# A change to a kernel

A Trainium2 kernel in raw Bass. Each change is traced through the code before it is run; then its result is given, and at the end why.

## The inputs

The reference program's inputs, by name, type and shape:

~~~text
x: float32 [8, 512, 320]
ctx_2048: float32 [8, 1601, 512]
fside_Bx4x4_0: float32 [8, 4, 4]
L0_xattn_w_q: float32 [320, 320]
L0_xattn_w_k: float32 [512, 320]
L0_xattn_w_v: float32 [512, 320]
L0_xattn_w_k_ip: float32 [512, 320]
L0_xattn_w_v_ip: float32 [512, 320]
L0_xattn_w_out: float32 [320, 320]
L0_xattn_b_out: float32 [320]
~~~

## The kernel

This version passes the check below. Parts that the changes do not touch are left out, as marked.

~~~python
import numpy as np
import concourse.bass as bass
from concourse import mybir
from contextlib import ExitStack
FP32 = mybir.dt.float32
BF16 = mybir.dt.bfloat16
ALU = mybir.AluOpType
ACT = mybir.ActivationFunctionType
AX = mybir.AxisListType
B, S, D, C = 8, 512, 320, 512
HEADS, DH = 20, 16
TOKENS = 1601
IPT = 8
TEXT = TOKENS - IPT
KEYS = 1600
GH = 4
NG = HEADS // GH
GR = GH * DH
CT = C // 128
QT = S // 128
FULL = KEYS // 128
TAIL = KEYS - FULL * 128
TAILV = TEXT - FULL * 128
KT = FULL + 1
HALF = KEYS // 2
CHUNK = HALF // 2
QHALF = S // 2
VW = DH + 1
PARTS = 3
K_BLOCKS = (0, 0, 0, 1, 1, 2)
Q_BLOCKS = (0, 1, 2, 0, 1, 0)
STACK = len(K_BLOCKS) * DH
ROWS = STACK + PARTS
SLOTS = (0, 1, 2, 3, 2)
EXPS = FULL * GH + GH // 2
UNITS = GH * QT * 2
SCALE = float(DH) ** -0.5
NEG = -10000.0
GRID_W, GRID_H = 32, 16
def work_plan(first, last):
    plan = {}
    def k_pieces(group, tiles):
        for n, kt in enumerate(tiles):
            plan[at[0], kt] = ("K", group, n // 2, n % 2)
    at = [0]
    plan[0, 0], plan[0, 1] = ("V", FULL - 1), ("V", FULL)
    k_pieces(2, (2, 3, 4, 5))
    plan[0, 6], plan[0, 7] = ("Q", 2), ("IP", 2)
    if not first:
        for t in range(QT):
            plan[0, 8 + t] = ("OUT", t)
    at = [1]
    k_pieces(3, (0, 2, 4, 6))
    plan[1, 7], plan[1, 9] = ("Q", 3), ("IP", 3)
    at = [2]
    k_pieces(4, (0, 1, 2, 3))
    plan[2, 4], plan[2, 5] = ("Q", 4), ("IP", 4)
    plan[2, 7], plan[2, 9] = ("WA",), ("WB",)
    at = [3]
    if not last:
        k_pieces(5, (0, 1, 2, 3))
        plan[3, 4], plan[3, 5] = ("Q", 5), ("IP", 5)
        k_pieces(6, (6, 7, 8, 9))
        plan[3, 10], plan[3, 12] = ("Q", 6), ("IP", 6)
    plan[4, 0], plan[4, 1] = ("TA",), ("TB",)
    if not last:
        for t in range(FULL - 1):
            plan[4, 2 + t] = ("V", t)
    return plan
NEG_AT = 11
def work_order(first, last):
    plan, order = work_plan(first, last), {}
    for g in range(NG):
        for kt in range(KT):
            if kt == NEG_AT and not (last and g == NG - 1):
                order["NEG", g + 1] = len(order)
            piece = plan.get((g, kt))
            if piece is not None and (piece[0] != "K" or piece[3] == 0):
                order[piece[:3] if piece[0] == "K" else piece] = len(order)
    return order
PRO = [("KIP",), ("VIP",)] + [p for g in (0, 1) for p in (("K", g, 0), ("K", g, 1), ("Q", g), ("IP", g))]
PRO += [("V", t) for t in range(FULL - 1)] + [("NEG", 0)]
PRO_ORDER = {p: n for n, p in enumerate(PRO)}
FIRST_WORK = len(work_order(True, False))
LOOP_WORK = len(work_order(False, False))
def units_at(g, kt):
    if g == 3:
        return (1, 1, 1, 1) if 2 <= kt <= 9 else (0, 0, 0, 0)
    if kt < 10:
        return (1, 0, 1, 1)
    return (1, 0, 1, 0) if kt == 10 else (0, 0, 0, 0)
def exps_of(kt):
    return range(GH) if kt < FULL else range(GH // 2)
def cross_attention(nc, x, x_t, ctx_t, ctx_ip_t, boxes, grid, own_rows, ident, w_q, w_k, w_v, w_k_ip, w_v_ip,
                    w_out, b_out, out):
    scratch_k = nc.dram_tensor("scratch_k", (NG, PARTS, GR, KEYS), BF16, kind="Internal").ap()
    scratch_q = nc.dram_tensor("scratch_q", (NG, PARTS, GR, S), BF16, kind="Internal").ap()
    scratch_r = nc.dram_tensor("scratch_r", (GH, S), FP32, kind="Internal").ap()
    ctx = ExitStack()
    with ctx:
        def sb(name, shape, dt=FP32):
            return ctx.enter_context(nc.sbuf_tensor(name, shape, dt))
        def sem(name):
            return ctx.enter_context(nc.semaphore(name))
# ... lines 105 to 126 left out
        q_stack = sb("q_stack", [128, 4, GH, S], BF16)
# ... lines 128 to 134 left out
        neg_rows = sb("neg_rows", [PARTS * UNITS // 2, 128], BF16)
# ... lines 136 to 146 left out
        s_ip = sb("s_ip", [128, QT, HEADS * IPT])
# ... lines 148 to 154 left out
        exp_bank = ctx.enter_context(nc.psum_tensor("exp_bank", [128, 2, 512], FP32))
        max_bank = ctx.enter_context(nc.psum_tensor("max_bank", [128, 4, 512], FP32))
        pv_bank = ctx.enter_context(nc.psum_tensor("pv_bank", [128, 512], FP32))
        work_bank = ctx.enter_context(nc.psum_tensor("work_bank", [128, 512], FP32))
# ... lines 159 to 179 left out
        neg_loaded = sem("neg_loaded")
# ... lines 181 to 189 left out
        ip_step = sem("ip_step")
# ... lines 191 to 193 left out
        work_full = sem("work_full")
        work_empty = sem("work_empty")
        out_stored = [sem(f"out_stored{i}") for i in range(2)]
        def work_number(b, piece, first, last):
            local = work_order(first, last)[piece]
            if first:
                return len(PRO) + local
            return b * LOOP_WORK + (len(PRO) + FIRST_WORK - LOOP_WORK + local)
        def batches(eng, body):
            body(0, True, False)
            with eng.Fori(1, B - 1) as b:
                body(b, False, False)
            body(B - 1, False, True)
        block = ctx.enter_context(nc.Block())
        @block.sync
        def _(sp):
            def store_k(b, g):
                sp.wait_ge(k_split, (b * NG + g) * 2 + 2)
                for half in range(2):
                    sp.dma_start(scratch_k[g % NG, :, :, half * HALF:(half + 1) * HALF].rearrange("a r n -> r a n"),
                                 k_parts[half * GR:(half + 1) * GR, :, :]).then_inc(k_stored, 16)
            def store_q(b, g):
                sp.wait_ge(q_step, (b * NG + g) * 4 + 4)
                for half in range(2):
                    sp.dma_start(scratch_q[g % NG, :, :, half * QHALF:(half + 1) * QHALF].rearrange("a r n -> r a n"),
                                 q_parts[half * GR:(half + 1) * GR, :, :]).then_inc(q_stored, 16)
            def slot_free(b, g, early_batch):
                if g == 4:
                    sp.wait_ge(scores_ready, (b * NG + g - 1) * EXPS)
                elif g == 2:
                    if not early_batch:
                        sp.wait_ge(scores_ready, (b * NG + g - 2) * EXPS)
                elif not early_batch:
                    sp.wait_ge(scores_ready, (b * NG + g - NG + 1) * EXPS)
            def load_k(b, g):
                sp.wait_ge(k_stored, (b * NG + g + 1) * 32)
                for n, part in enumerate(K_BLOCKS):
                    sp.dma_start(k_stack[n * DH:(n + 1) * DH, SLOTS[g % NG], :, :],
                                 scratch_k[g % NG, part].rearrange("(h i) n -> i h n", i=DH))\
                      .then_inc(stack_loaded[g % NG], 16)
            def load_q(b, g):
                sp.wait_ge(q_stored, (b * NG + g + 1) * 32)
                for n, part in enumerate(Q_BLOCKS):
                    sp.dma_start(q_stack[n * DH:(n + 1) * DH, SLOTS[g % NG], :, :],
                                 scratch_q[g % NG, part].rearrange("(h i) n -> i h n", i=DH))\
                      .then_inc(stack_loaded[g % NG], 16)
            def stack_group(b, g, early_batch):
                store_k(b, g)
                slot_free(b, g, early_batch)
                load_k(b, g)
                store_q(b, g)
                load_q(b, g)
            def load_batch(b):
                for c in range(CT):
                    sp.dma_start(ctxt[:, c, :], ctx_t[b, c * 128:(c + 1) * 128, :]).then_inc(ctx_loaded, 16)
                sp.dma_start(xt[:, 0:2, :], x_t[b, 0:256, :].rearrange("(c p) n -> p c n", p=128)).then_inc(x_loaded, 16)
                sp.dma_start(xt[0:64, 2, :], x_t[b, 256:D, :]).then_inc(x_loaded, 16)
            def negative_rows(group_no, g, number):
                sp.wait_ge(work_empty, number + 1)
                sp.dma_start(q_stack[STACK:ROWS, SLOTS[g % NG], :, :], neg_rows[:, :]).then_inc(neg_loaded, 16)
            def normalise(group_no, g, out_done):
                sp.wait_ge(o_read, group_no + 1)
                sp.dma_start(sums[:, :], o_sum[DH:128:32, :]).then_inc(sums_loaded, 16)
                sp.wait_ge(recips_ready, group_no + 1)
                sp.dma_start(scratch_r.rearrange("h (c n) -> (h c) n", n=GH * S // 128), recips[:, :])\
                  .then_inc(recips_stored, 16)
                sp.wait_ge(recips_stored, (group_no + 1) * 16)
                sp.dma_start(r_wide[:, :], scratch_r.unsqueeze(1).to_broadcast([GH, 32, S])).then_inc(r_wide_loaded, 16)
                sp.wait_ge(o_scaled, group_no + 1)
                if out_done is not None:
                    sp.wait_ge(work_full, out_done + 1)
                for h in range(GH):
                    row = (g % 2) * GR + h * DH
                    sp.dma_start(o_t[row:row + DH, g // 2, :], o_sum[h * 32:h * 32 + DH, :]).then_inc(o_packed, 16)
            def store_out(b, t, number):
                sp.wait_ge(work_empty, number + 1)
                sp.dma_start(out[b, t * 128:(t + 1) * 128, :], out_sb[:, t % 2, :]).then_inc(out_stored[t % 2], 16)
            sp.dma_start(ctx_ip, ctx_ip_t.rearrange("(c p) n -> p c n", p=128)).then_inc(weights_ip_loaded, 16)
            sp.dma_start(wk_ip, w_k_ip.rearrange("(c p) n -> p c n", p=128)).then_inc(weights_ip_loaded, 16)
            sp.dma_start(wv_ip, w_v_ip.rearrange("(c p) n -> p c n", p=128)).then_inc(weights_ip_loaded, 16)
            sp.dma_start(wk[:, :, :], w_k.rearrange("(c p) n -> p c n", p=128)).then_inc(weights_loaded, 16)
            load_batch(0)
            sp.dma_start(wq[:, 0:2, :], w_q[0:256, :].rearrange("(c p) n -> p c n", p=128)).then_inc(weights_loaded, 16)
            sp.dma_start(wq[0:64, 2, :], w_q[256:D, :]).then_inc(weights_loaded, 16)
            sp.dma_start(wv[:, :, :], w_v.rearrange("(c p) n -> p c n", p=128)).then_inc(weights_loaded, 16)
            sp.dma_start(wout[:, 0:2, :], w_out[0:256, :].rearrange("(c p) n -> p c n", p=128)).then_inc(weights_loaded, 16)
            sp.dma_start(wout[0:64, 2, :], w_out[256:D, :]).then_inc(weights_loaded, 16)
            sp.dma_start(wout[96:97, 2, :], b_out.unsqueeze(0)).then_inc(weights_loaded, 16)
            stack_group(0, 0, True)
            stack_group(0, 1, True)
            negative_rows(0, 0, PRO_ORDER["NEG", 0])
            def body(b, first, last):
                number = lambda piece: work_number(b, piece, first, last)
                for g in range(NG):
                    group_no = b * NG + g
                    if g == 0 and not first:
                        sp.dma_start(xres[:, :, :], x[b - 1].rearrange("(t p) d -> p t d", p=128))\
                          .then_inc(residual_loaded, 16)
                    if g or not first:
                        normalise(group_no - 1, (g - 1) % NG, number(("OUT", QT - 1)) if g == 1 and not first else None)
                    if g < 2:
                        stack_group(b, g + 2, first)
                    elif g == 2:
                        store_k(b, 4)
                        store_q(b, 4)
                        if not last:
                            sp.wait_ge(work_full, number(("Q", 4)) + 1)
                            load_batch(b + 1)
                    elif g == 3:
                        slot_free(b, 4, first)
                        load_k(b, 4)
                        load_q(b, 4)
                        if not last:
                            stack_group(b, 5, False)
                            stack_group(b, 6, False)
                    if g == 0 and not first:
                        for t in range(QT):
                            store_out(b - 1, t, number(("OUT", t)))
                    if not (last and g == NG - 1):
                        negative_rows(group_no + 1, g + 1, number(("NEG", g + 1)))
            batches(sp, body)
            end = len(PRO) + FIRST_WORK + (B - 2) * LOOP_WORK + len(work_order(False, True))
            sp.dma_start(xres[:, :, :], x[B - 1].rearrange("(t p) d -> p t d", p=128)).then_inc(residual_loaded, 16)
            normalise(B * NG - 1, NG - 1, None)
            for t in range(QT):
                store_out(B - 1, t, end + t)
            for i in range(2):
                sp.wait_ge(out_stored[i], B * QT // 2 * 16)
        @block.tensor
        def _(pe):
            def bank_free(number):
                if number is not None:
                    pe.wait_ge(work_empty, number)
            def k_piece(g, c, ct_range, number):
                for ct in ct_range:
                    for half in range(2):
                        keys = half * HALF + c * CHUNK
                        last = nc.tensor.matmul(work_bank[half * GR:(half + 1) * GR, 0:CHUNK],
                                                wk[:, ct, (g % NG) * GR:(g % NG + 1) * GR], ctxt[:, ct, keys:keys + CHUNK],
                                                start=(ct == 0), stop=(ct == CT - 1))
                if ct_range[-1] == CT - 1:
                    last.then_inc(work_full, 1)
            def q_piece(g, number):
                for ct, rows in enumerate((128, 128, 64)):
                    for half in range(2):
                        last = nc.tensor.matmul(work_bank[half * GR:(half + 1) * GR, 0:QHALF],
                                                wq[0:rows, ct, (g % NG) * GR:(g % NG + 1) * GR],
                                                xt[0:rows, ct, half * QHALF:(half + 1) * QHALF],
                                                start=(ct == 0), stop=(ct == 2))
                last.then_inc(work_full, 1)
            def ip_piece(g, q_number, kip_count):
                pe.wait_ge(work_empty, q_number + 1)
                pe.wait_ge(kip_ready, kip_count)
                for n in range(2):
                    last = nc.tensor.matmul(work_bank[:, n * 64:(n + 1) * 64], q_full[:, n * 128:(n + 1) * 128],
                                            kip_own[:, g % NG, :, :].rearrange("p h t -> p (h t)"), start=True, stop=True)
                last.then_inc(work_full, 1)
            def v_piece(t):
                if t < FULL:
                    for ct in range(CT):
                        last = nc.tensor.matmul(work_bank[:, 0:D], ctxt[:, ct, t * 128:(t + 1) * 128], wv[:, ct, :],
                                                start=(ct == 0), stop=(ct == CT - 1))
                else:
                    for ct in range(CT):
                        for odd in range(2):
                            last = nc.tensor.matmul(work_bank[odd * TAIL:odd * TAIL + TAILV, 0:D],
                                                    ctxt[:, ct, FULL * 128:TEXT], wv[:, ct, :],
                                                    start=(ct == 0), stop=(ct == CT - 1))
                last.then_inc(work_full, 1)
            def out_piece(t):
                for k, rows in enumerate((128, 128, 97, 128)):
                    last = nc.tensor.matmul(work_bank[:, 0:D], o_t[0:rows, k, t * 128:(t + 1) * 128], wout[0:rows, k, :],
                                            start=(k == 0), stop=(k == 3))
                last.then_inc(work_full, 1)
            def negative_piece(group_no):
                pe.wait_ge(neg_step, group_no * 5 + 5)
                nc.tensor.transpose(work_bank[:, :].bitcast(BF16)[:, 0:128],
                                    neg_parts[:, :, :].rearrange("p a m -> p (a m)"), ident_b[:, :]).then_inc(work_full, 1)
            def work(b, piece, first, last, kt, g):
                number = lambda p: work_number(b, p, first, last)
# ... lines 374 to 412 left out
            def max_unit(group_no, g, u, first_group):
                h, t, half = u // (2 * QT), u // 2 % QT, u % 2
                if not (first_group and u < 2):
                    pe.wait_ge(max_taken, group_no * UNITS + u - 1)
                slot = SLOTS[g % NG]
                for c in range(2):
                    keys = half * HALF + c * CHUNK
                    last = nc.tensor.matmul(max_bank[:, (u % 2) * 2 + c, 0:CHUNK],
                                            q_stack[0:STACK, slot, h, t * 128:(t + 1) * 128],
                                            k_stack[0:STACK, slot, h, keys:keys + CHUNK], start=True, stop=True)
                last.then_inc(max_scores, 1)
            def exp_tile(group_no, g, kt, j, first_group):
                n, slot = kt * GH + j, SLOTS[g]
                if not (first_group and n < 2):
                    pe.wait_ge(probs_ready, group_no * EXPS + n - 1)
                if kt < FULL:
                    last = nc.tensor.matmul(exp_bank[:, n % 2, :], k_stack[0:ROWS, slot, j, kt * 128:(kt + 1) * 128],
                                            q_stack[0:ROWS, slot, j, :], start=True, stop=True)
                else:
                    for odd in range(2):
                        h = 2 * j + odd
                        last = nc.tensor.matmul(exp_bank[odd * TAIL:(odd + 1) * TAIL, n % 2, :],
                                                k_stack[0:ROWS, slot, h, FULL * 128:KEYS], q_stack[0:ROWS, slot, h, :],
                                                start=True, stop=True)
                last.then_inc(scores_ready, 1)
            def pv_tile(group_no, g, kt):
                pe.wait_ge(probs_ready, group_no * EXPS + kt * GH + len(exps_of(kt)))
                if kt == 0:
                    pe.wait_ge(o_read, group_no)
                for h in range(GH):
                    head = g * GH + h
                    p = probs[:, kt % 2, h, :] if kt < FULL else probs_tail[:, h // 2, :]
                    last = nc.tensor.matmul(pv_bank[h * 32:h * 32 + VW, :], v_ones[:, kt, head * VW:(head + 1) * VW], p,
                                            start=(kt == 0), stop=(kt == FULL))
                last.then_inc(pv_done, 1)
# ... lines 448 to 487 left out
            def body(b, first, last):
                plan = work_plan(first, last)
                for g in range(NG):
                    group_no = b * NG + g
                    units = iter(range(UNITS))
                    def next_units(n):
                        for _ in range(n):
                            u = next(units)
                            if u == 0:
                                nb = b + 1 if g < NG - 1 else b + 2
                                pe.wait_ge(stack_loaded[(g + 1) % NG], nb * 192)
                            max_unit(group_no + 1, g + 1, u, False)
                    pe.wait_ge(neg_loaded, (group_no + 1) * 16)
                    for kt in range(KT):
                        places = (0,) * 4 if last and g == NG - 1 else units_at(g, kt)
                        tiles = list(exps_of(kt))
                        for j in tiles[:2]:
                            exp_tile(group_no, g, kt, j, first and g == 0)
                        next_units(places[0])
                        if kt:
                            pv_tile(group_no, g, kt - 1)
                        elif g or not first:
                            pv_tile(group_no - 1, (g - 1) % NG, FULL)
                        next_units(places[1])
                        if kt == NEG_AT and not (last and g == NG - 1):
                            pe.wait_ge(work_empty, work_number(b, ("NEG", g + 1), first, last))
                            negative_piece(group_no + 1)
                        for j in tiles[2:]:
                            exp_tile(group_no, g, kt, j, first and g == 0)
                        next_units(places[2])
                        if (g, kt) in plan:
                            work(b, plan[g, kt], first, last, kt, g)
                        next_units(places[3])
# ... lines 521 to 524 left out
            for t in range(QT):
                pe.wait_ge(work_empty, end + t)
                out_piece(t)
        @block.scalar
        def _(act):
            def copy(dst, src):
                return nc.scalar.activation(dst, src, ACT.Copy)
            def k_first_part(b, g, c, number):
                act.wait_ge(work_full, number + 1)
                if c == 0:
                    act.wait_ge(k_stored, (b * NG + g) * 32)
                copy(k_parts[:, 0, c * CHUNK:(c + 1) * CHUNK], work_bank[:, 0:CHUNK]).then_inc(k_high, 1)
            def q_copy(b, g, number):
                act.wait_ge(work_full, number + 1)
                act.wait_ge(q_step, (b * NG + g) * 4)
                copy(q_full[:, :], work_bank[:, 0:QHALF]).then_inc(work_empty, 1)
            def v_copy(b, t, number, reused):
                act.wait_ge(work_full, number + 1)
                if reused:
                    act.wait_ge(pv_done, (b * NG - 1) * KT + t + 1)
                v = v_ones[:, t, :].rearrange("p (h d) -> p h d", d=VW)
                w = work_bank[:, 0:D].rearrange("p (h d) -> p h d", d=DH)
                if t < FULL:
                    copy(v[:, :, 0:DH], w[:, :, :]).then_inc(work_empty, 1)
                else:
                    copy(v[0:TAILV, 0:HEADS:2, 0:DH], w[0:TAILV, 0:HEADS:2, :])
                    copy(v[TAIL:TAIL + TAILV, 1:HEADS:2, 0:DH], w[TAIL:TAIL + TAILV, 1:HEADS:2, :]).then_inc(work_empty, 1)
            def negative_copy(group_no, number, first_group):
                act.wait_ge(work_full, number + 1)
                if not first_group:
                    act.wait_ge(neg_loaded, group_no * 16)
                copy(neg_rows[:, :], work_bank[:, :].bitcast(BF16)[0:PARTS * UNITS // 2, 0:128]).then_inc(work_empty, 1)
            def exp_tile(group_no, kt, j, first_group):
                n = kt * GH + j
                act.wait_ge(scores_ready, group_no * EXPS + n + 1)
                if j == 0:
                    if kt == FULL:
                        if not first_group:
                            act.wait_ge(pv_done, group_no * KT)
                    elif kt >= 2:
                        act.wait_ge(pv_done, group_no * KT + kt - 1)
                    elif not first_group:
                        act.wait_ge(pv_done, group_no * KT + kt - 2)
                dst = probs[:, kt % 2, j, :] if kt < FULL else probs_tail[:, j, :]
                nc.scalar.activation(dst, exp_bank[:, n % 2, :], ACT.Exp, scale=SCALE).then_inc(probs_ready, 1)
            def o_copy(group_no):
                act.wait_ge(pv_done, (group_no + 1) * KT)
                act.wait_ge(o_packed, group_no * 64)
                copy(o_sum[:, :], pv_bank[:, :]).then_inc(o_read, 1)
            act.wait_ge(work_full, 1)
            copy(kip[:, :, :].rearrange("p g n -> p (g n)"), work_bank[:, 0:D]).then_inc(work_empty, 1)
            act.wait_ge(work_full, 2)
            copy(vip[:, 0:2, :].rearrange("p m n -> p (m n)"), work_bank[:, 0:128])
            copy(vip[0:64, 2, :], work_bank[0:64, 128:192]).then_inc(work_empty, 1)
            for g in range(2):
                for c in range(2):
                    k_first_part(0, g, c, PRO_ORDER["K", g, c])
                q_copy(0, g, PRO_ORDER["Q", g])
            act.wait_ge(cleared, 8)
            for t in range(FULL - 1):
                v_copy(0, t, PRO_ORDER["V", t], False)
            negative_copy(0, PRO_ORDER["NEG", 0], True)
            def body(b, first, last):
                plan = work_plan(first, last)
                for g in range(NG):
                    group_no = b * NG + g
                    for kt in range(KT):
                        tiles = list(exps_of(kt))
                        for j in tiles[:2]:
                            exp_tile(group_no, kt, j, first and g == 0)
                        if kt == 0 and (g or not first):
                            o_copy(group_no - 1)
                        if kt == NEG_AT and not (last and g == NG - 1):
                            negative_copy(group_no + 1, work_number(b, ("NEG", g + 1), first, last), False)
                        for j in tiles[2:]:
                            exp_tile(group_no, kt, j, first and g == 0)
                        if (g, kt) == (2, 7):
                            act.wait_ge(ip_step, b * 5 + 3)
                            nc.scalar.activation(s_ip[:, :, :], s_ip[:, :, :], ACT.Exp).then_inc(ip_exp, 1)
                        piece = plan.get((g, kt))
                        if piece is None:
                            continue
                        kind = piece[0]
                        if kind == "K":
                            if piece[3] == 1:
                                k_first_part(b, piece[1], piece[2], work_number(b, piece[:3], first, last))
                            continue
                        number = work_number(b, piece, first, last)
                        if kind == "Q":
                            q_copy(b, piece[1], number)
                        elif kind == "V":
                            if piece[1] >= FULL - 1:
                                v_copy(b, piece[1], number, not first)
                            else:
                                v_copy(b + 1, piece[1], number, True)
                        elif kind == "WA":
                            act.wait_ge(work_full, number + 1)
                            copy(wout[64:128, 3, :], work_bank[64:128, 0:D]).then_inc(work_empty, 1)
                        elif kind == "WB":
                            act.wait_ge(work_full, number + 1)
                            copy(wout[0:64, 3, :], work_bank[0:64, 0:D])
                            copy(wout[64:96, 2, :], work_bank[64:96, 0:D]).then_inc(work_empty, 1)
                        elif kind == "TA":
                            act.wait_ge(work_full, number + 1)
                            copy(o_t[:, 3, :], work_bank[:, :]).then_inc(work_empty, 1)
                        elif kind == "TB":
                            act.wait_ge(work_full, number + 1)
                            copy(o_t[64:96, 2, :], work_bank[64:96, :]).then_inc(work_empty, 1)
            batches(act, body)
            o_copy(B * NG - 1)
        @block.vector
        def _(dve):
            def k_remainder(b, g, c, number, reused=True):
                dve.wait_ge(k_high, (b * NG + g) * 2 + c + 1)
                if reused:
                    dve.wait_ge(k_split, (b * NG + g) * 2 + c - 1)
                nc.vector.tensor_tensor(k_rest[:, c, :], work_bank[:, 0:CHUNK], k_parts[:, 0, c * CHUNK:(c + 1) * CHUNK],
                                        ALU.subtract).then_inc(work_empty, 1)
            def ip_scale(g, number):
                dve.wait_ge(work_full, number + 1)
                src = work_bank[:, 0:128].rearrange("p (n f m) -> p n f m", n=2, f=2)
                for half in range(2):
                    last = nc.vector.tensor_scalar(
                        s_ip[:, half * 2:half * 2 + 2, (g % NG) * 32:(g % NG + 1) * 32], src[:, :, half, :], SCALE, None, ALU.mult)
                last.then_inc(work_empty, 1)
            def take_max(group_no, u):
                dve.wait_ge(max_scores, group_no * UNITS + u + 1)
                nc.vector.reduce_max(half_max[:, u:u + 1], max_bank[:, (u % 2) * 2:(u % 2) * 2 + 2, 0:CHUNK], AX.XY)\
                  .then_inc(max_taken, 1)
            def negative_parts(group_no):
                dve.wait_ge(max_taken, (group_no + 1) * UNITS)
                nc.vector.reduce_max(neg_max[:, :], half_max[:, :].rearrange("p (m f) -> p m f", f=2), AX.X, negate=True)\
                  .then_inc(neg_step, 1)
                dve.wait_ge(neg_step, group_no * 5 + 1)
                nc.vector.tensor_copy(neg_parts[:, 0, :], neg_max[:, :]).then_inc(neg_step, 1)
                dve.wait_ge(neg_step, group_no * 5 + 2)
                nc.vector.tensor_tensor(neg_rest[:, :], neg_max[:, :], neg_parts[:, 0, :], ALU.subtract).then_inc(neg_step, 1)
                dve.wait_ge(neg_step, group_no * 5 + 3)
                nc.vector.tensor_copy(neg_parts[:, 1, :], neg_rest[:, :]).then_inc(neg_step, 1)
                dve.wait_ge(neg_step, group_no * 5 + 4)
                nc.vector.tensor_tensor(neg_parts[:, 2, :], neg_rest[:, :], neg_parts[:, 1, :], ALU.subtract)\
                  .then_inc(neg_step, 1)
            def invert_sums(group_no):
                dve.wait_ge(sums_loaded, (group_no + 1) * 16)
                dve.wait_ge(recips_stored, group_no * 16)
                nc.vector.reciprocal(recips[:, :], sums[:, :]).then_inc(recips_ready, 1)
            def ip_softmax_1(b):
                scores = s_ip[:, :, :].rearrange("p q (h t) -> p q h t", t=IPT)
                m = mask[:, bass.ds(b, 1), :, :].rearrange("p o q t -> p (o q) t")
                dve.wait_ge(ip_step, b * 5)
                nc.vector.tensor_tensor(scores, scores, m.unsqueeze(2).to_broadcast([128, QT, HEADS, IPT]), ALU.add)\
                  .then_inc(ip_step, 1)
                dve.wait_ge(ip_step, b * 5 + 1)
                nc.vector.reduce_max(ip_max[:, :, :], scores, AX.X).then_inc(ip_step, 1)
                dve.wait_ge(ip_step, b * 5 + 2)
                nc.vector.tensor_tensor(scores, scores, ip_max[:, :, :].unsqueeze(3).to_broadcast([128, QT, HEADS, IPT]),
                                        ALU.subtract).then_inc(ip_step, 1)
            def ip_softmax_2(b):
                scores = s_ip[:, :, :].rearrange("p q (h t) -> p q h t", t=IPT)
                dve.wait_ge(ip_exp, b + 1)
                nc.vector.reduce_sum(ip_sum[:, :, :], scores, AX.X).then_inc(ip_exp_sum, 1)
                dve.wait_ge(ip_exp_sum, b + 1)
                nc.vector.reciprocal(ip_max[:, :, :], ip_sum[:, :, :]).then_inc(ip_step, 1)
                dve.wait_ge(ip_step, b * 5 + 4)
                nc.vector.tensor_tensor(p_ip[:, :, :].rearrange("p q (h t) -> p q h t", t=IPT), scores,
                                        ip_max[:, :, :].unsqueeze(3).to_broadcast([128, QT, HEADS, IPT]), ALU.mult)\
                  .then_inc(ip_step, 1)
            def out_add(b, t, number):
                dve.wait_ge(work_full, number + 1)
                if t == 0:
                    dve.wait_ge(residual_loaded, b * 16)
                dve.wait_ge(out_stored[t % 2], ((b - 1) * 2 + t // 2) * 16)
                nc.vector.tensor_tensor(out_sb[:, t % 2, :], work_bank[:, 0:D], xres[:, t, :], ALU.add)\
                  .then_inc(work_empty, 1)
            nc.vector.memset(pv_bank[:, :], 0.0).then_inc(cleared, 1)
            nc.vector.memset(v_ones[:, :, :], 0.0).then_inc(mask_step, 1)
            dve.wait_ge(mask_step, 1)
            v = v_ones[:, :, :].rearrange("p t (h d) -> p t h d", d=VW)
            nc.vector.memset(v[:, 0:FULL, :, DH], 1.0).then_inc(cleared, 1)
            nc.vector.memset(v[0:TAILV, FULL, 0:HEADS:2, DH], 1.0).then_inc(cleared, 1)
            nc.vector.memset(v[TAIL:TAIL + TAILV, FULL, 1:HEADS:2, DH], 1.0).then_inc(cleared, 1)
            nc.vector.memset(o_t[96:97, 2, :], 1.0).then_inc(cleared, 1)
            dve.wait_ge(consts_loaded, 64)
            nc.vector.tensor_copy(ident_b[:, :], ident_f[:, :]).then_inc(cleared, 1)
            nc.vector.memset(neg_parts[:, :, :], 0.0).then_inc(cleared, 1)
# ... lines 710 to 712 left out
            for n, (axis, corner, op) in enumerate(tests):
                place = grid_sb[:, axis, :].unsqueeze(1).unsqueeze(3).to_broadcast([128, B, QT, 4])
                limit = box[:, :, :, corner].unsqueeze(2).to_broadcast([128, B, QT, 4])
                nc.vector.tensor_tensor((cmp if n else inside)[:, :, :, :], place, limit, op).then_inc(mask_step, 1)
                step += 1
                dve.wait_ge(mask_step, step)
                if n:
                    nc.vector.tensor_tensor(inside[:, :, :, :], inside[:, :, :, :], cmp[:, :, :, :], ALU.mult)\
                      .then_inc(mask_step, 1)
                    step += 1
                    dve.wait_ge(mask_step, step)
            nc.vector.tensor_scalar(mask[:, :, :, IPT // 2:IPT], inside[:, :, :, :], -NEG, NEG, ALU.mult, ALU.add)\
              .then_inc(mask_step, 1)
            nc.vector.reduce_max(outside[:, :, :], inside[:, :, :, :], AX.X).then_inc(mask_step, 1)
            dve.wait_ge(mask_step, step + 2)
            nc.vector.tensor_scalar(mask[:, :, :, 0:IPT // 2], outside[:, :, :].unsqueeze(3).to_broadcast([128, B, QT, 4]),
                                    NEG, None, ALU.mult).then_inc(mask_step, 1)
            dve.wait_ge(mask_step, step + 3)
            for g in range(2):
                for c in range(2):
# ... lines 733 to 737 left out
            def body(b, first, last):
                plan = work_plan(first, last)
                for g in range(NG):
                    group_no = b * NG + g
                    units = iter(range(UNITS))
                    for kt in range(KT):
                        places = (0,) * 4 if last and g == NG - 1 else units_at(g, kt)
                        for _ in range(sum(places)):
                            u = next(units)
                            take_max(group_no + 1, u)
                            if u == UNITS - 1:
                                negative_parts(group_no + 1)
                        piece = plan.get((g, kt))
                        if kt == 1 and (g or not first):
                            invert_sums(group_no - 1)
                        if piece is not None and (piece[0] != "K" or piece[3] == 1):
                            number = work_number(b, piece[:3] if piece[0] == "K" else piece, first, last)
                            if piece[0] == "K":
                                k_remainder(b, piece[1], piece[2], number)
                            elif piece[0] == "IP":
                                ip_scale(piece[1], number)
                            elif piece[0] == "OUT":
                                out_add(b, piece[1], number)
                        if (g, kt) == (2, 6):
                            ip_softmax_1(b)
                        if (g, kt) == (2, 8):
                            ip_softmax_2(b)
            batches(dve, body)
            end = len(PRO) + FIRST_WORK + (B - 2) * LOOP_WORK + len(work_order(False, True))
            invert_sums(B * NG - 1)
            for t in range(QT):
                out_add(B, t, end + t)
        @block.gpsimd
        def _(pool):
            def split_k(b, g, c, number):
                pool.wait_ge(work_empty, number + 1)
                part = k_parts[:, :, c * CHUNK:(c + 1) * CHUNK]
                nc.gpsimd.tensor_tensor(part[:, 1, :], k_rest[:, c, :], zero[:, :].to_broadcast([128, CHUNK]), ALU.add).then_inc(k_mid, 1)
                pool.wait_ge(k_mid, (b * NG + g) * 2 + c + 1)
                nc.gpsimd.tensor_tensor(part[:, 2, :], k_rest[:, c, :], part[:, 1, :], ALU.subtract).then_inc(k_split, 1)
            def split_q(b, g, number):
                done = (b * NG + g) * 4
                pool.wait_ge(work_empty, number + 1)
                pool.wait_ge(q_stored, (b * NG + g) * 32)
                nc.gpsimd.tensor_tensor(q_parts[:, 0, :], q_full[:, :], zero[:, :].to_broadcast([128, QHALF]), ALU.add).then_inc(q_step, 1)
                pool.wait_ge(q_step, done + 1)
                nc.gpsimd.tensor_tensor(q_rest[:, :], q_full[:, :], q_parts[:, 0, :], ALU.subtract).then_inc(q_step, 1)
                pool.wait_ge(q_step, done + 2)
                nc.gpsimd.tensor_tensor(q_parts[:, 1, :], q_rest[:, :], zero[:, :].to_broadcast([128, QHALF]), ALU.add).then_inc(q_step, 1)
                pool.wait_ge(q_step, done + 3)
                nc.gpsimd.tensor_tensor(q_parts[:, 2, :], q_rest[:, :], q_parts[:, 1, :], ALU.subtract).then_inc(q_step, 1)
            def own_k(b):
                src = kip[:, :, bass.ds(b * IPT, IPT)].unsqueeze(2).to_broadcast([128, NG, 8, IPT])
                nc.gpsimd.tensor_tensor(kip_own[:, :, :, :], src,
                                        own[:, :].unsqueeze(1).unsqueeze(3).to_broadcast([128, NG, 8, IPT]), ALU.mult)\
                  .then_inc(kip_ready, 1)
            def own_v(b):
                src = vip[:, :, bass.ds(b * IPT, IPT)]
                nc.gpsimd.tensor_tensor(vip_own[:, 0:2, :, :], src[:, 0:2, :].unsqueeze(2).to_broadcast([128, 2, 8, IPT]),
                                        own[:, :].unsqueeze(1).unsqueeze(3).to_broadcast([128, 2, 8, IPT]), ALU.mult)
                nc.gpsimd.tensor_tensor(vip_own[0:64, 2, 0:GH, :], src[0:64, 2, :].unsqueeze(1).to_broadcast([64, GH, IPT]),
                                        own[0:64, 0:GH].unsqueeze(2).to_broadcast([64, GH, IPT]), ALU.mult).then_inc(vip_ready, 1)
            def scale_o(group_no):
                pool.wait_ge(r_wide_loaded, (group_no + 1) * 16)
                nc.gpsimd.tensor_tensor(o_sum[:, :], o_sum[:, :], r_wide[:, :], ALU.mult).then_inc(o_scaled, 1)
# ... lines 803 to 808 left out
            pool.wait_ge(cleared, 8)
            pool.wait_ge(work_empty, 2)
            own_k(0)
            for g in range(2):
                for c in range(2):
                    split_k(0, g, c, PRO_ORDER["K", g, c])
                split_q(0, g, PRO_ORDER["Q", g])
            pool.wait_ge(q_step, 8)
            nc.gpsimd.memset(k_stack[STACK:ROWS, :, :, :], 1.0).then_inc(ones_ready, 1)
            pool.wait_ge(ones_ready, 1)
            def body(b, first, last):
                number = lambda piece: work_number(b, piece, first, last)
                for g in range(NG):
                    if g or not first:
                        scale_o(b * NG + g - 1)
                    for group in (g + 2,) if g < 3 else (5, 6) if g == 3 and not last else ():
                        for c in range(2):
                            split_k(b, group, c, number(("K", group, c)))
                        split_q(b, group, number(("Q", group)))
                    if g == 1:
                        own_v(b)
                    if g == 2 and not last:
                        pool.wait_ge(work_full, number(("IP", 4)) + 1)
                        own_k(b + 1)
            batches(pool, body)
            scale_o(B * NG - 1)
def kernel(x, ctx_2048, fside_Bx4x4_0, L0_xattn_w_q, L0_xattn_w_k, L0_xattn_w_v, L0_xattn_w_k_ip, L0_xattn_w_v_ip,
           L0_xattn_w_out, L0_xattn_b_out):
# ... lines 837 to 858 left out
    for name, a in arrays.items():
        a = np.ascontiguousarray(a)
        feeds[f"in_{name}"] = a
        args.append(nc.dram_tensor(f"in_{name}", a.shape, mybir.dt.from_np(a.dtype), kind="ExternalInput").ap())
    out = nc.dram_tensor("out", (B, S, D), FP32, kind="ExternalOutput").ap()
# ... lines 864 to 867 left out
~~~

## The check

Each version is built for the chip and then run in the instruction-level simulator with its race detector on. The run must end, and the outputs must be finite and agree with the reference within bounds. A version can fail by a data race, a semaphore race, a deadlock, NaN or inf, wrong values, a read of memory that it has not written, or a refusal by the build. The simulator fills memory that was never written with NaN and refuses most reads of bytes that still belong to an earlier tile. The race detector takes semaphore waits and drains, with what follows from them, as order. Queue order serves between TensorE's matmuls and transposes, except in the row-tile case below; on another engine it does not order a compute instruction's write after an earlier compute instruction's read, whatever the distance. It also counts as data races, when nothing orders them, two engines on one PSUM bank and 32-partition quadrant, reads included; two matmuls from different row tiles of one tiling mode into one bank and quadrant; and two Pool instructions in which different Q7 cores both read or both write the same 16 partitions, the cores being counted from each operand's start partition. A wait on an engine's compute instruction covers its earlier compute instructions. Most reads of SBUF or PSUM bytes last written under another tensor's name are refused, padding included.

## Change 1, to the kernel above

~~~diff
--- before.py
+++ after.py
@@ -38,35 +38,23 @@
 NEG = -10000.0
 GRID_W, GRID_H = 32, 16
 def work_plan(first, last):
-    plan = {}
-    def k_pieces(group, tiles):
-        for n, kt in enumerate(tiles):
-            plan[at[0], kt] = ("K", group, n // 2, n % 2)
-    at = [0]
-    plan[0, 0], plan[0, 1] = ("V", FULL - 1), ("V", FULL)
-    k_pieces(2, (2, 3, 4, 5))
-    plan[0, 6], plan[0, 7] = ("Q", 2), ("IP", 2)
+    plan = {(0, 0): ("V", FULL - 1), (0, 1): ("V", FULL), (0, 6): ("Q", 2), (0, 7): ("IP", 2),
+            (1, 7): ("Q", 3), (1, 9): ("IP", 3),
+            (2, 7): ("WA",), (2, 9): ("WB",), (2, 11): ("Q", 4), (2, 12): ("IP", 4),
+            (4, 0): ("TA",), (4, 1): ("TB",)}
+    k_turns = {2: ((0, 2), (0, 3), (0, 4), (0, 5)), 3: ((1, 0), (1, 2), (1, 4), (1, 6)),
+               4: ((1, 11), (1, 12), (2, 1), (2, 3))}
     if not first:
-        for t in range(QT):
-            plan[0, 8 + t] = ("OUT", t)
-    at = [1]
-    k_pieces(3, (0, 2, 4, 6))
-    plan[1, 7], plan[1, 9] = ("Q", 3), ("IP", 3)
-    at = [2]
-    k_pieces(4, (0, 1, 2, 3))
-    plan[2, 4], plan[2, 5] = ("Q", 4), ("IP", 4)
-    plan[2, 7], plan[2, 9] = ("WA",), ("WB",)
-    at = [3]
+        plan.update({(0, 9 + t): ("OUT", t) for t in range(QT)})
     if not last:
-        k_pieces(5, (0, 1, 2, 3))
-        plan[3, 4], plan[3, 5] = ("Q", 5), ("IP", 5)
-        k_pieces(6, (6, 7, 8, 9))
-        plan[3, 10], plan[3, 12] = ("Q", 6), ("IP", 6)
-    plan[4, 0], plan[4, 1] = ("TA",), ("TB",)
-    if not last:
-        for t in range(FULL - 1):
-            plan[4, 2 + t] = ("V", t)
+        k_turns.update({5: ((3, 0), (3, 1), (3, 2), (3, 3)), 6: ((3, 6), (3, 7), (3, 8), (3, 9))})
+        plan.update({(3, 4): ("Q", 5), (3, 5): ("IP", 5), (3, 11): ("Q", 6), (3, 12): ("IP", 6)})
+        plan.update({(4, 2 + t): ("V", t) for t in range(FULL - 1)})
+    for group, turns in k_turns.items():
+        plan.update({at: ("K", group, n // 2, n % 2) for n, at in enumerate(turns)})
     return plan
+SPLITS = ((("K", 2, 0), ("K", 2, 1), ("Q", 2)), (("K", 3, 0), ("K", 3, 1), ("Q", 3), ("K", 4, 0)), (("K", 4, 1), ("Q", 4)),
+          (("K", 5, 0), ("K", 5, 1), ("Q", 5), ("K", 6, 0), ("K", 6, 1), ("Q", 6)), ())
 NEG_AT = 11
 def work_order(first, last):
     plan, order = work_plan(first, last), {}
@@ -83,12 +71,15 @@
 PRO_ORDER = {p: n for n, p in enumerate(PRO)}
 FIRST_WORK = len(work_order(True, False))
 LOOP_WORK = len(work_order(False, False))
+UNITS_AT = ((3, 3, 4, 4, 3, 3, 3, 2, 2, 3, 2), (4, 2, 4, 2, 4, 2, 4, 3, 2, 3, 2), (3, 4, 3, 4, 3, 3, 2, 3, 3, 3, 1),
+            (0, 0, 0, 4, 4, 4, 5, 4, 4, 4, 3), (2, 3, 4, 3, 3, 3, 3, 3, 3, 3, 2))
+PLACES = ((0, 0, 0, 0), (1, 0, 0, 0), (0, 0, 2, 0), (1, 0, 1, 1), (1, 1, 1, 1), (2, 1, 1, 1))
+LAST_PLACES = ((0, 0, 0, 0), (1, 0, 0, 0), (1, 1, 0, 0), (1, 1, 1, 0))
+assert all(sum(u) == UNITS for u in UNITS_AT)
 def units_at(g, kt):
-    if g == 3:
-        return (1, 1, 1, 1) if 2 <= kt <= 9 else (0, 0, 0, 0)
-    if kt < 10:
-        return (1, 0, 1, 1)
-    return (1, 0, 1, 0) if kt == 10 else (0, 0, 0, 0)
+    if kt >= len(UNITS_AT[g]):
+        return PLACES[0]
+    return (LAST_PLACES if kt == len(UNITS_AT[g]) - 1 else PLACES)[UNITS_AT[g][kt]]
 def exps_of(kt):
     return range(GH) if kt < FULL else range(GH // 2)
 def cross_attention(nc, x, x_t, ctx_t, ctx_ip_t, boxes, grid, own_rows, ident, w_q, w_k, w_v, w_k_ip, w_v_ip,
@@ -243,14 +234,12 @@
                 load_k(b, g)
                 store_q(b, g)
                 load_q(b, g)
-            def load_batch(b):
+            def load_ctx(b):
                 for c in range(CT):
                     sp.dma_start(ctxt[:, c, :], ctx_t[b, c * 128:(c + 1) * 128, :]).then_inc(ctx_loaded, 16)
+            def load_x(b):
                 sp.dma_start(xt[:, 0:2, :], x_t[b, 0:256, :].rearrange("(c p) n -> p c n", p=128)).then_inc(x_loaded, 16)
                 sp.dma_start(xt[0:64, 2, :], x_t[b, 256:D, :]).then_inc(x_loaded, 16)
-            def negative_rows(group_no, g, number):
-                sp.wait_ge(work_empty, number + 1)
-                sp.dma_start(q_stack[STACK:ROWS, SLOTS[g % NG], :, :], neg_rows[:, :]).then_inc(neg_loaded, 16)
             def normalise(group_no, g, out_done):
                 sp.wait_ge(o_read, group_no + 1)
                 sp.dma_start(sums[:, :], o_sum[DH:128:32, :]).then_inc(sums_loaded, 16)
@@ -272,7 +261,8 @@
             sp.dma_start(wk_ip, w_k_ip.rearrange("(c p) n -> p c n", p=128)).then_inc(weights_ip_loaded, 16)
             sp.dma_start(wv_ip, w_v_ip.rearrange("(c p) n -> p c n", p=128)).then_inc(weights_ip_loaded, 16)
             sp.dma_start(wk[:, :, :], w_k.rearrange("(c p) n -> p c n", p=128)).then_inc(weights_loaded, 16)
-            load_batch(0)
+            load_ctx(0)
+            load_x(0)
             sp.dma_start(wq[:, 0:2, :], w_q[0:256, :].rearrange("(c p) n -> p c n", p=128)).then_inc(weights_loaded, 16)
             sp.dma_start(wq[0:64, 2, :], w_q[256:D, :]).then_inc(weights_loaded, 16)
             sp.dma_start(wv[:, :, :], w_v.rearrange("(c p) n -> p c n", p=128)).then_inc(weights_loaded, 16)
@@ -281,7 +271,6 @@
             sp.dma_start(wout[96:97, 2, :], b_out.unsqueeze(0)).then_inc(weights_loaded, 16)
             stack_group(0, 0, True)
             stack_group(0, 1, True)
-            negative_rows(0, 0, PRO_ORDER["NEG", 0])
             def body(b, first, last):
                 number = lambda piece: work_number(b, piece, first, last)
                 for g in range(NG):
@@ -289,28 +278,30 @@
                     if g == 0 and not first:
                         sp.dma_start(xres[:, :, :], x[b - 1].rearrange("(t p) d -> p t d", p=128))\
                           .then_inc(residual_loaded, 16)
+                    if g == 3:
+                        slot_free(b, 4, first)
+                        load_k(b, 4)
+                        load_q(b, 4)
                     if g or not first:
                         normalise(group_no - 1, (g - 1) % NG, number(("OUT", QT - 1)) if g == 1 and not first else None)
                     if g < 2:
                         stack_group(b, g + 2, first)
                     elif g == 2:
                         store_k(b, 4)
+                        if not last:
+                            sp.wait_ge(work_full, number(("K", 4, 1)) + 1)
+                            load_ctx(b + 1)
                         store_q(b, 4)
                         if not last:
                             sp.wait_ge(work_full, number(("Q", 4)) + 1)
-                            load_batch(b + 1)
+                            load_x(b + 1)
                     elif g == 3:
-                        slot_free(b, 4, first)
-                        load_k(b, 4)
-                        load_q(b, 4)
                         if not last:
                             stack_group(b, 5, False)
                             stack_group(b, 6, False)
                     if g == 0 and not first:
                         for t in range(QT):
                             store_out(b - 1, t, number(("OUT", t)))
-                    if not (last and g == NG - 1):
-                        negative_rows(group_no + 1, g + 1, number(("NEG", g + 1)))
             batches(sp, body)
             end = len(PRO) + FIRST_WORK + (B - 2) * LOOP_WORK + len(work_order(False, True))
             sp.dma_start(xres[:, :, :], x[B - 1].rearrange("(t p) d -> p t d", p=128)).then_inc(residual_loaded, 16)
@@ -549,11 +540,13 @@
                 else:
                     copy(v[0:TAILV, 0:HEADS:2, 0:DH], w[0:TAILV, 0:HEADS:2, :])
                     copy(v[TAIL:TAIL + TAILV, 1:HEADS:2, 0:DH], w[TAIL:TAIL + TAILV, 1:HEADS:2, :]).then_inc(work_empty, 1)
-            def negative_copy(group_no, number, first_group):
+            def negative_copy(group_no, g, number, first_group):
                 act.wait_ge(work_full, number + 1)
                 if not first_group:
                     act.wait_ge(neg_loaded, group_no * 16)
                 copy(neg_rows[:, :], work_bank[:, :].bitcast(BF16)[0:PARTS * UNITS // 2, 0:128]).then_inc(work_empty, 1)
+                act.wait_ge(work_empty, number + 1)
+                act.dma_start(q_stack[STACK:ROWS, SLOTS[g % NG], :, :], neg_rows[:, :]).then_inc(neg_loaded, 16)
             def exp_tile(group_no, kt, j, first_group):
                 n = kt * GH + j
                 act.wait_ge(scores_ready, group_no * EXPS + n + 1)
@@ -583,7 +576,7 @@
             act.wait_ge(cleared, 8)
             for t in range(FULL - 1):
                 v_copy(0, t, PRO_ORDER["V", t], False)
-            negative_copy(0, PRO_ORDER["NEG", 0], True)
+            negative_copy(0, 0, PRO_ORDER["NEG", 0], True)
             def body(b, first, last):
                 plan = work_plan(first, last)
                 for g in range(NG):
@@ -595,10 +588,10 @@
                         if kt == 0 and (g or not first):
                             o_copy(group_no - 1)
                         if kt == NEG_AT and not (last and g == NG - 1):
-                            negative_copy(group_no + 1, work_number(b, ("NEG", g + 1), first, last), False)
+                            negative_copy(group_no + 1, g + 1, work_number(b, ("NEG", g + 1), first, last), False)
                         for j in tiles[2:]:
                             exp_tile(group_no, kt, j, first and g == 0)
-                        if (g, kt) == (2, 7):
+                        if (g, kt) == (3, 1):
                             act.wait_ge(ip_step, b * 5 + 3)
                             nc.scalar.activation(s_ip[:, :, :], s_ip[:, :, :], ACT.Exp).then_inc(ip_exp, 1)
                         piece = plan.get((g, kt))
@@ -668,10 +661,10 @@
                 dve.wait_ge(sums_loaded, (group_no + 1) * 16)
                 dve.wait_ge(recips_stored, group_no * 16)
                 nc.vector.reciprocal(recips[:, :], sums[:, :]).then_inc(recips_ready, 1)
-            def ip_softmax_1(b):
+            def ip_softmax_1(b, number):
                 scores = s_ip[:, :, :].rearrange("p q (h t) -> p q h t", t=IPT)
                 m = mask[:, bass.ds(b, 1), :, :].rearrange("p o q t -> p (o q) t")
-                dve.wait_ge(ip_step, b * 5)
+                dve.wait_ge(work_empty, number + 1)
                 nc.vector.tensor_tensor(scores, scores, m.unsqueeze(2).to_broadcast([128, QT, HEADS, IPT]), ALU.add)\
                   .then_inc(ip_step, 1)
                 dve.wait_ge(ip_step, b * 5 + 1)
@@ -758,9 +751,9 @@
                                 ip_scale(piece[1], number)
                             elif piece[0] == "OUT":
                                 out_add(b, piece[1], number)
-                        if (g, kt) == (2, 6):
-                            ip_softmax_1(b)
-                        if (g, kt) == (2, 8):
+                        if (g, kt) == (3, 0):
+                            ip_softmax_1(b, work_number(b, ("IP", 4), first, last))
+                        if (g, kt) == (3, 2):
                             ip_softmax_2(b)
             batches(dve, body)
             end = len(PRO) + FIRST_WORK + (B - 2) * LOOP_WORK + len(work_order(False, True))
@@ -821,10 +814,11 @@
                 for g in range(NG):
                     if g or not first:
                         scale_o(b * NG + g - 1)
-                    for group in (g + 2,) if g < 3 else (5, 6) if g == 3 and not last else ():
-                        for c in range(2):
-                            split_k(b, group, c, number(("K", group, c)))
-                        split_q(b, group, number(("Q", group)))
+                    for piece in SPLITS[g] if g < 3 or not last else ():
+                        if piece[0] == "K":
+                            split_k(b, piece[1], piece[2], number(piece))
+                        else:
+                            split_q(b, piece[1], number(piece))
                     if g == 1:
                         own_v(b)
                     if g == 2 and not last:
~~~

### Trace

Step 1, the hunks in order.
- `work_plan` is rewritten: K4 moves to (1,11), (1,12), (2,1), (2,3); Q4/IP4 to (2,11)/(2,12); OUT to (0,9..12); Q6 to (3,11). `SPLITS` is new.
- `UNITS_AT`, `PLACES` and `LAST_PLACES` replace the uniform `units_at`: max_bank, half_max.
- `load_batch` becomes `load_ctx` and `load_x`; sync's `negative_rows` goes.
- On sync, K4/Q4 loads precede `normalise` at g == 3, and `load_ctx` follows K4's second piece.
- `negative_copy` issues the neg_rows DMA from the scalar queue.
- The IP softmax moves from (2,6..8) to (3,0..2); its first wait becomes `work_empty`.
- Pool walks `SPLITS`.

Step 2, plan collisions and numbering. Group 0 uses 0–7 and 9–12; group 1 uses 0,2,4,6,7,9,11,12; group 2 uses 1,3,7,9,11,12; group 3 uses 0–9,11,12 with K5 at 0–3, Q5/IP5 at 4–5, K6 at 6–9. No key is written twice. `work_order` numbers NEG before the piece of kt 11, and PE issues `negative_piece` before `work` there. ACT also takes `negative_copy` before its piece. K4,0 gets its number at (1,11), after NEG, and finishes at (1,12); no other work piece falls between its halves, nor between (2,1) and (2,3). Work numbers and PE issue order agree.

Step 3, unit tables. UNITS = 4*4*2 = 32. Sums: 3+3+4+4+3+3+3+2+2+3+2 = 32; 4+2+4+2+4+2+4+3+2+3+2 = 32; 3+4+3+4+3+3+2+3+3+3+1 = 32; 12+5+12+3 = 32; 2+3+4+24-1: recounted as 2+3+4+3*7+2 = 32. Each PLACES row sums to its index (5 gives 2+1+1+1). The last entries 2,2,1,3,2 index `LAST_PLACES` legally and leave the fourth place empty. All units end at kt 10, ahead of NEG at 11. DVE uses `sum(places)`, so both engines count alike. max_bank's reuse is by `pe.wait_ge(max_taken, group_no * UNITS + u - 1)`, independent of placement.

Step 4, the NEG DMA on the scalar queue. Is the copy complete before the DMA reads neg_rows? `act.wait_ge(work_empty, number + 1)` precedes it; the count number+1 is reached only by this copy, because PE waits for each piece's emptying before the next. Is neg_rows overwritten early? `act.wait_ge(neg_loaded, group_no * 16)` covers the previous DMA: for group 1, 16. Are q_stack rows 96:99 still being read? The slot of group g+1 was last read by exps of an earlier group (slot 2: group 2 for group 4, group 4 for next batch's group 2). ACT has waited on `scores_ready` for kt 11 of group g, later in PE order. PE reads after `neg_loaded`, (group_no+1)*16. A plain DMA from ACT is hardware-generated, as the Trainium skill says of DMAs issued from SP or ACT. Closed.

Step 5, the waits that sync lost. Did a later sync DMA lean on work_empty of NEG? xres is reloaded after `store_out` has waited for every OUT. o_t is guarded by `out_done` at g == 1. sums is guarded by `recips_ready`, r_wide and scratch_r by `o_scaled`. Stack slots use `slot_free`: group 5 waits (b*5+1)*EXPS, group 4 waits (b*5+3)*EXPS. None needs the removed wait.

Step 6, ctxt and xt. ctxt's readers in batch b are V11, V12 at (0,0), (0,1) and K2–K4, the last at (2,3). `load_ctx(b + 1)` waits work_full for ("K",4,1), whose increment covers earlier matmuls in PE order. xt's last reader is Q4, and `load_x` waits for it. Both loads use the same semaphores with the same amounts. PE's waits on ctx_loaded and x_loaded sit in the left-out part of `work`; K5 still starts at (3,0), Q5 at (3,4).

Step 7, K4 early: k_parts and k_rest. At (1,12) ACT runs `act.wait_ge(k_stored, (b * NG + g) * 32)` with g = 4, so K3's stores are complete. Sync stores K3 at g == 1 after `normalise(0)`, which depends on OUT3 at (0,12) and Pool's `scale_o(0)`, both earlier. Pool's order K3,0 K3,1 Q3 K4,0 releases K3 and Q3 first. DVE waits k_split (b*5+4)*2-1 for k_rest chunk 0, which K3,0 satisfies. q_full and q_parts keep their q_step and q_stored waits. Closed.

Step 8, a cycle around g == 3? Sync waits scores_ready (b*5+3)*EXPS: all of group 2. PE's group 2 needs stack_loaded[3] (sync g == 1), WA's vip_own (Pool's own_v after K4,0 at (1,12)) and Q4's bank; none needs sync's g == 3. Sync g == 2 waits only for Q4 at (2,11) and Pool's split. `load_q(4)` then follows q_stored. DVE at (3,1) sits in `invert_sums` until `normalise(2)` loads sums; that needs `o_copy(2)` at ACT (3,0), which needs o_packed 2*64 from batch 0's groups 0 and 1, already packed, and group 2's last pv. ACT at (3,1) needs ip_step b*5+3 from DVE (3,0), before the block. K5,1 waits for DVE (3,1); sync's loads do not wait for K5. Units of group 4 start at kt 3 and wait stack_loaded[4]. No cycle.

Step 9, the softmax. At DVE (3,0), `dve.wait_ge(work_empty, number + 1)` for IP4 orders DVE's s_ip writes at (2,12), and the earlier IP pieces, before the mask add. ACT's exp waits for step 3 and DVE's sum waits for ip_exp, so five ip_step counts per batch remain. s_ip is rewritten by `ip_scale(5)` at (3,5). Is the write ordered after the p_ip multiply's read on the same engine at (3,2)? DVE's K5,1 remainder at (3,3) follows that multiply and increments work_empty; PE's Q5 waits for it, ACT's q_copy empties Q5, IP5 waits for that, and `ip_scale` waits work_full. The chain covers the read. ip_max rewritten by the reciprocal is after ip_exp, hence after the subtract. TA reads p_ip at (4,0), later; its wait lies in the left-out part.

Step 10, kip_own and last batch. `own_k(b+1)` waits work_full of IP4, now (2,12); IP5 at (3,5) waits kip_ready. Pool goes on to `scale_o(2)`, which sync's `normalise(2)` feeds. In the last batch `SPLITS[g] if g < 3 or not last` skips group 3's K5 and K6, matching the plan; group 4's tuple is empty. OUT at (0,9..12) keeps out_stored pairing: OUT2 waits for OUT0's store, which sync issues after stack_group(2), finished from work at (0,6).

Step 11, weighing. No fault was found. The riskiest new access is `ip_scale(5)` overwriting s_ip three steps after its last read; the K5,1 remainder's work_empty increment closes it. The unseen waits in `work` leave some doubt. The forecast is a pass.

Verdict before the run: it passes the check (chance of passing: 86 in 100).

### Result

The version passed the check.

## Why change 1 passed

A near version failed with a data race:

~~~text
RaceCondition: Single-core race (core 0)
READ(s_ip) without proper synchronization with prior op WRITE(s_ip) which is DVE instruction #188, but this READ is only synchronized with DVE instructions through #187.
Prior Instruction I-9872 : DVE TensorScalarPtr wait:S[work_full]>=41 out=[dt.float32@s_ip_set+128:[[640, 128], [160, 2], [1, 32]]] in=[dt.float32@work_bank_set:[[512, 128], [64, 2], [1, 32]], 0.25] op0=AluOpType.mult reverse0=False op1=AluOpType.bypass reverse1=False apply_transpose=False is_tensor_scalar_addr=False is_scalar_tensor_tensor=False is_tensor_tensor_scan=False negate_second_output=False 
[cut]
~~~

From that version to this one:

~~~diff
--- before.py
+++ after.py
@@ -662,8 +662,8 @@
                 dve.wait_ge(recips_stored, group_no * 16)
                 nc.vector.reciprocal(recips[:, :], sums[:, :]).then_inc(recips_ready, 1)
-            def ip_softmax_1(b):
+            def ip_softmax_1(b, number):
                 scores = s_ip[:, :, :].rearrange("p q (h t) -> p q h t", t=IPT)
                 m = mask[:, bass.ds(b, 1), :, :].rearrange("p o q t -> p (o q) t")
-                dve.wait_ge(ip_step, b * 5)
+                dve.wait_ge(work_empty, number + 1)
                 nc.vector.tensor_tensor(scores, scores, m.unsqueeze(2).to_broadcast([128, QT, HEADS, IPT]), ALU.add)\
                   .then_inc(ip_step, 1)
@@ -753,5 +753,5 @@
                                 out_add(b, piece[1], number)
                         if (g, kt) == (3, 0):
-                            ip_softmax_1(b)
+                            ip_softmax_1(b, work_number(b, ("IP", 4), first, last))
                         if (g, kt) == (3, 2):
                             ip_softmax_2(b)
~~~

Moving the image-prompt softmax puts its first read of `s_ip` at (3,0), directly behind `ip_scale(4)` at (2,12) on DVE. No max units lie between: kt 11 and 12 have none, and `UNITS_AT[3]` starts `(0, 0, 0, 4, …)`. `invert_sums` comes only at (3,1).

By the check's rule, waits order such a read and queue position does not. The Vector page also says that the DRAIN does not make a same-engine read-after-write safe.

The near version waited on `ip_step, b * 5`, which counts softmax steps and is 0 for batch 0. Its message names a write at `s_ip_set+128`, wait `work_full]>=41`. That is `ip_scale(4)`, half 0: 4 × 32 = 128, and IP4 is number 22 + 18 = 40. The reader is cut; likely it is the mask add.

`dve.wait_ge(work_empty, number + 1)` instead waits for IP4's own second write, and by the check's rule this covers the first.

The passing kernel had the old wait too. There three max units at (2,6) stood between: unit 20's matmul waits for unit 18's `max_taken`, whose DVE instruction follows `ip_scale(4)` at (2,5).

On a chip. No chip run of this version is shown, and a pass in the simulator leaves that open.

The trace in hindsight. The forecast was right. Step 9 decided it: the new `work_empty` wait orders the writes of (2,12) before the mask add. Step 11 named another access, `ip_scale(5)`, as the riskiest; its chain through K5,1, Q5 and IP5 holds, but the near run broke at IP4.

Step 8 is false in "Sync g == 2 waits only for Q4 at (2,11) and Pool's split": that turn first runs `normalise(group_no - 1, …)`, with waits on `o_read`, `recips_ready`, `recips_stored` and `o_scaled`, and also waits for `("K", 4, 1)`. Its finding of no cycle stands, as the run ended.

That TA reads `p_ip`, and PE's waits for the loads, rest on left-out lines; the pass shows for the simulator that the waits suffice, not what TA reads.

To carry over. When a schedule change moves a read next to a write on the same Vector queue, check that its wait counts that write or a later compute instruction of that engine, or that instructions between them order the pair, as those at the old place did.
